# A change to a kernel

A Trainium2 kernel in raw Bass. Each change is traced through the code before it is run; then its result is given, and at the end why.

## The inputs

From the reference program:

~~~python
kernel_name = 'mk_adaln_ffn_d1_seqx_r4_4272a4'
~~~

The reference program's inputs, by name, type and shape:

~~~text
x: float32 [128, 64, 1024]
cond_128: float32 [128, 128]
L0_cond_W0: float32 [128, 128]
L0_cond_b0: float32 [128]
L0_cond_W1: float32 [128, 128]
L0_cond_b1: float32 [128]
L0_cond_W2: float32 [128, 8]
L0_cond_b2: float32 [8]
L0_cond_weight: float32 [8, 64, 64, 1]
L0_cond_bias_k: float32 [8, 64]
L0_ffn_router_weight: float32 [64, 1024]
L0_ffn_router_bias: float32 [64]
L0_ffn_expert_bias: float32 [64, 1024]
~~~

## The kernel

This version passes the check below.

~~~python
import concourse.bass as bass
from concourse import mybir
from contextlib import ExitStack
import itertools
FP32 = mybir.dt.float32
ALU = mybir.AluOpType
ACT = mybir.ActivationFunctionType
AX = mybir.AxisListType
P = 128
B, C, H = 128, 64, 1024
K = 8
NE = 64
TOP = 8
D = 128
PAIR = P // C
NJ = B // PAIR
GT = 4
NG = NJ // GT
TILE = P * H
HC = H // P
BANK = 512
HH = H // BANK
UNITS = GT * HH
CU = BANK // P
OS = 8
GS = C // OS
SLOTS = 2 * GT
STEADY = 4
STEPS = 9
def adaln_ffn_kernel(nc, x, cond, w0, b0, w1, b1, w2, b2, weight, bias_k, router, router_bias, expert_bias, out):
    x_tiles = x.rearrange("b c h -> (b c) h").rearrange("(j p) h -> j p h", p=P)
    x_flat, out_flat = x.rearrange("b c h -> (b c h)"), out.rearrange("b c h -> (b c h)")
    w_koi = weight.rearrange("k o i u -> k o (i u)")
    def tile_at(flat, start):
        return flat[bass.ds(start, TILE)].rearrange("(p h) -> p h", p=P)
    ctx = ExitStack()
    with ctx:
        def sb(name, shape):
            return ctx.enter_context(nc.sbuf_tensor(name, shape, FP32))
        def bank(name):
            return ctx.enter_context(nc.psum_tensor(name, [P, BANK], FP32))
        def sem(name):
            return ctx.enter_context(nc.semaphore(name))
        x_sb = sb("x_sb", [P, SLOTS, H])
        xe_sb = sb("xe_sb", [P, GT, PAIR, H])
        xT_sb = sb("xT_sb", [P, HC, GT * P])
        out_sb = sb("out_sb", [P, GT, H])
        zT_sb = sb("zT_sb", [P, PAIR * P])
        z_sb = sb("z_sb", [P, GT + 1, NE])
        at_blocks = sb("at_blocks", [P, GT, P])
        logit_bias = sb("logit_bias", [P, GT, NE])
        logits = sb("logits", [P, GT, NE])
        shifted = sb("shifted", [P, GT, NE])
        expd = sb("expd", [P, GT, NE])
        rest = sb("rest", [P, GT, NE])
        kept = sb("kept", [P, GT, NE])
        row_max = sb("row_max", [P, GT])
        top8 = sb("top8", [P, GT, TOP])
        exp_sum = sb("exp_sum", [P, GT])
        top_sum = sb("top_sum", [P, GT])
        inv_sum = sb("inv_sum", [P, GT])
        w_sum = sb("w_sum", [P, GT])
        out_bias = sb("out_bias", [P, 2, GT])
        mix = sb("mix", [P, GT, C + NE])
        mixT_sb = sb("mixT_sb", [P, GT, P])
        aT_all = sb("aT_all", [P, NJ, C])
        aT_top = sb("aT_top", [C, NJ, PAIR, C])
        ab_all = sb("ab_all", [P, NJ])
        rT_sb = sb("rT_sb", [P, HC, NE])
        r_sum = sb("r_sum", [P, NE])
        rb_sb = sb("rb_sb", [P, NE])
        ident = sb("ident", [P, P])
        ones = sb("ones", [P, P])
        own_half = sb("own_half", [P, PAIR])
        own_slice = sb("own_slice", [P, OS])
        cond_sb = sb("cond_sb", [B, D])
        condT_sb = sb("condT_sb", [D, B])
        w0_sb, w1_sb, w2_sb = sb("w0_sb", [D, D]), sb("w1_sb", [D, D]), sb("w2_sb", [D, K])
        b0_sb, b1_sb, b2_sb = sb("b0_sb", [D, 1]), sb("b1_sb", [D, 1]), sb("b2_sb", [B, K])
        h1T_sb, h2T_sb = sb("h1T_sb", [D, B]), sb("h2T_sb", [D, B])
        att_logits, att_shifted, att_exp = sb("att_logits", [B, K]), sb("att_shifted", [B, K]), sb("att_exp", [B, K])
        att_max, att_total, att_inv = sb("att_max", [B, 1]), sb("att_total", [B, 1]), sb("att_inv", [B, 1])
        att_wide = sb("att_wide", [B, PAIR, K, OS])
        att_diag = sb("att_diag", [P, OS, NJ])
        router_sb = sb("router_sb", [NE, H])
        w_rows = sb("w_rows", [P, GS, PAIR, C])
        bias_rows = sb("bias_rows", [P, PAIR, C])
        xT_ps = [bank("xT_ps0"), bank("xT_ps1")]
        out_ps = [bank("out_ps0"), bank("out_ps1")]
        zT_ps, z_ps, logit_ps, mixT_ps = bank("zT_ps"), bank("z_ps"), bank("logit_ps"), bank("mixT_ps")
        condT_ps, h1_ps, h2_ps, att_ps = mixT_ps[:, 0:B], mixT_ps[:, B:2 * B], mixT_ps[:, 2 * B:3 * B], mixT_ps[:, 3 * B:3 * B + K]
        rT_ps, r_sum_ps = z_ps[:, 0:HC * NE], out_ps[0][:, 0:NE]
        attT_ps, ab_ps = logit_ps[:, 0:B], logit_ps[:, B:B + NJ]
        net_loaded = [sem(f"net_loaded{layer}") for layer in range(3)]
        mats_loaded = sem("mats_loaded")
        router_loaded = sem("router_loaded")
        experts_loaded = sem("experts_loaded")
        x_loaded = [sem(f"x_loaded{s}") for s in range(SLOTS)]
        stored = [sem(f"stored{k}") for k in range(GT)]
        consts_set = sem("consts_set")
        zeros_set = sem("zeros_set")
        net_pe = sem("net_pe")
        net_act = sem("net_act")
        net_dve = sem("net_dve")
        rT_done, rT_kept = sem("rT_done"), sem("rT_kept")
        r_sum_done, r_sum_kept = sem("r_sum_done"), sem("r_sum_kept")
        dve_consts = sem("dve_consts")
        ab_done, ab_kept = sem("ab_done"), sem("ab_kept")
        aT_done = sem("aT_done")
        aT_kept_act, aT_kept_dve = sem("aT_kept_act"), sem("aT_kept_dve")
        aT_top_ready = sem("aT_top_ready")
        xT_done, xT_kept = sem("xT_done"), sem("xT_kept")
        zT_done, zT_kept = sem("zT_done"), sem("zT_kept")
        z_done, z_kept = sem("z_done"), sem("z_kept")
        logits_done = sem("logits_done")
        blocks_ready, logit_bias_ready = sem("blocks_ready"), sem("logit_bias_ready")
        shifted_ready, exp_ready = sem("shifted_ready"), sem("exp_ready")
        mix_ready, mixT_done, mixT_scaled = sem("mix_ready"), sem("mixT_done"), sem("mixT_scaled")
        out_bias_ready = sem("out_bias_ready")
        mixT_x_ready, mixT_e_ready = sem("mixT_x_ready"), sem("mixT_e_ready")
        chain = sem("chain")
        logit_bias_scaled = sem("logit_bias_scaled")
        xe_ready = sem("xe_ready")
        out_done = sem("out_done")
        out_kept = sem("out_kept")
        def iterations(eng, body, first=1, last=NG):
            for g in range(first, STEADY):
                body(g, g % 2)
            with eng.Fori(0, (last - STEADY) // 2) as n:
                for parity in range(2):
                    body(2 * n + (STEADY + parity), parity, n)
            for g in range(last, NG + 2):
                body(g, g % 2)
        def loads(g, parity, n, older=0):
            return (g - older) // 2 + 1 if n is None else n + STEADY // 2 + 1 - (older if parity == 0 else 0)
        def stages(g, n):
            return (True, True, True) if n is not None else (g < NG, 1 <= g <= NG, 2 <= g)
        def aT_slice(s):
            return aT_all[:].rearrange("p j (a s) -> p a j s", s=GS)[:, :, :, s]
        block = ctx.enter_context(nc.Block())
        @block.sync
        def _(sp):
            def load_x(s):
                sp.dma_start(x_sb[:, s, :], x_tiles[s]).then_inc(x_loaded[s], 16)
            load_x(0)
            sp.dma_start(router_sb[:], router).then_inc(router_loaded, 16)
            sp.dma_start(rb_sb[:], router_bias.partition_broadcast(P)).then_inc(router_loaded, 16)
            for s in range(1, SLOTS):
                load_x(s)
            for k in range(GT):
                for p in range(PAIR):
                    sp.dma_start(xe_sb[C:P, k, p, :], expert_bias).then_inc(experts_loaded, 16)
            def early(value):
                register = sp.alloc_register(f"early{next(names)}")
                sp.reg_mov(register, value)
                return sp.snap(register, min_val=0, max_val=UNITS * NG)
            names = itertools.count()
            def body(g, parity, n=None):
                transposing, _, putting_out = stages(g, n)
                load_at = [GT * TILE * (g + 1) + TILE * k for k in range(GT)]
                store_at = [GT * TILE * (g - 2) + TILE * k for k in range(GT)]
                slot_free = [GT * (g - 1) + k + 1 for k in range(GT)]
                kept = [UNITS * (g - 2) + HH * (k + 1) for k in range(GT)]
                if n is not None:
                    kept = [early(v) for v in kept]
                for k in range(GT):
                    if n is not None or (transposing and 1 <= g <= NG - 2):
                        s = (1 - parity) * GT + k
                        sp.wait_ge(xe_ready, slot_free[k])
                        sp.dma_start(x_sb[:, s, :], tile_at(x_flat, load_at[k])).then_inc(x_loaded[s], 16)
                    if putting_out:
                        sp.wait_ge(out_kept, kept[k])
                        sp.dma_start(tile_at(out_flat, store_at[k]), out_sb[:, k, :]).then_inc(stored[k], 16)
            iterations(sp, body, last=NG - 2)
            for k in range(GT):
                sp.wait_ge(stored[k], 16 * NG)
        @block.gpsimd
        def _(pool):
            pool.memset(ident[:], 0.0).then_inc(consts_set, 1)
            pool.wait_ge(consts_set, 1)
            pool.affine_select(out=ident[:], in_=ident[:], compare_op=ALU.not_equal, fill=1.0, base=0,
                               pattern=[[-1, P]], channel_multiplier=1).then_inc(consts_set, 1)
            pool.memset(ones[:], 1.0).then_inc(consts_set, 1)
            pool.wait_ge(r_sum_kept, 1)
            pool.wait_ge(router_loaded, 32)
            pool.wait_ge(ab_kept, 1)
            pool.wait_ge(aT_kept_act, GS // 2)
            pool.wait_ge(aT_kept_dve, GS // 2)
            pool.wait_ge(dve_consts, 2)
            def body(g, parity, n=None):
                _, routing, _ = stages(g, n)
                if not routing:
                    return
                q = g - 1
                if n is not None or q >= 1:
                    pool.wait_ge(logits_done, q)
                pool.tensor_tensor(at_blocks[:].rearrange("p k (a c) -> p k a c", a=PAIR),
                                   aT_all[:, bass.ds(GT * q, GT), :].unsqueeze(2).to_broadcast([P, GT, PAIR, C]),
                                   own_half[:].unsqueeze(1).unsqueeze(3).to_broadcast([P, GT, PAIR, C]),
                                   ALU.mult).then_inc(blocks_ready, 1)
                if n is not None or q >= 1:
                    pool.wait_ge(shifted_ready, q)
                pool.tensor_tensor(logit_bias[:], ab_all[:, bass.ds(GT * q, GT)].unsqueeze(2).to_broadcast([P, GT, NE]),
                                   r_sum[:].unsqueeze(1).to_broadcast([P, GT, NE]), ALU.mult).then_inc(logit_bias_scaled, 1)
                pool.wait_ge(logit_bias_scaled, q + 1)
                pool.tensor_tensor(logit_bias[:], logit_bias[:], rb_sb[:].unsqueeze(1).to_broadcast([P, GT, NE]),
                                   ALU.add).then_inc(logit_bias_ready, 1)
            iterations(pool, body)
        @block.scalar
        def _(act):
            act.dma_start(cond_sb[:], cond).then_inc(net_loaded[0], 16)
            act.dma_start(w0_sb[:], w0).then_inc(net_loaded[0], 16)
            act.dma_start(b0_sb[:], b0.unsqueeze(1)).then_inc(net_loaded[0], 16)
            act.dma_start(w1_sb[:], w1).then_inc(net_loaded[1], 16)
            act.dma_start(b1_sb[:], b1.unsqueeze(1)).then_inc(net_loaded[1], 16)
            act.dma_start(w2_sb[:], w2).then_inc(net_loaded[2], 16)
            act.dma_start(b2_sb[:], b2.partition_broadcast(B)).then_inc(net_loaded[2], 16)
            act.wait_ge(zeros_set, 1)
            for p in range(PAIR):
                rows = slice(C * p, C * p + C)
                act.dma_start(w_rows[rows, :, p, :], w_koi.rearrange("k (s g) i -> (k s) g i", g=GS)).then_inc(mats_loaded, 16)
                act.dma_start(bias_rows[rows, p, :],
                              bias_k.unsqueeze(1).to_broadcast([K, OS, C])).then_inc(mats_loaded, 16)
            def keep_xT(g, u):
                act.wait_ge(xT_done, UNITS * g + u + 1)
                k, h = u // HH, u % HH
                nc.scalar.activation(xT_sb[:, CU * h:CU * h + CU, P * k:P * k + P],
                                     xT_ps[h][:].rearrange("p (c t) -> p c t", c=CU), ACT.Copy).then_inc(xT_kept, 1)
            def keep_out(g, parity, u, n):
                q, k, h = g - 2, u // HH, u % HH
                if h == 0 and (n is not None or q >= 1):
                    act.wait_ge(stored[k], 16 * q)
                if u == 0:
                    act.wait_ge(out_bias_ready, q + 1)
                act.wait_ge(out_done, UNITS * q + u + 1)
                nc.scalar.activation(out_sb[:, k, BANK * h:BANK * h + BANK], out_ps[h][:], ACT.Identity,
                                     bias=out_bias[:, parity, k:k + 1]).then_inc(out_kept, 1)
            def keep_z(g):
                act.wait_ge(z_done, g)
                nc.scalar.activation(z_sb[:, 0:GT, :], z_ps[:, 0:GT * NE].rearrange("p (m e) -> p m e", m=GT),
                                     ACT.Copy).then_inc(z_kept, 1)
            def body(g, parity, n=None):
                transposing, routing, putting_out = stages(g, n)
                if routing:
                    act.wait_ge(zT_done, g)
                    nc.scalar.activation(zT_sb[:], zT_ps[:, 0:PAIR * P], ACT.Copy).then_inc(zT_kept, 1)
                    if not transposing:
                        keep_z(g)
                for u in range(UNITS + 1):
                    if transposing and u < UNITS:
                        keep_xT(g, u)
                    if routing and transposing and u == 1:
                        keep_z(g)
                    if putting_out and u >= 1:
                        keep_out(g, parity, u - 1, n)
                    if routing and u == 3:
                        act.wait_ge(shifted_ready, g)
                        nc.scalar.activation(expd[:], shifted[:], ACT.Exp).then_inc(exp_ready, 1)
                if routing:
                    act.wait_ge(mixT_done, g)
                    nc.scalar.activation(mixT_sb[C:P], mixT_ps[C:P, :].rearrange("p (k t) -> p k t", k=GT),
                                         ACT.Copy).then_inc(mixT_e_ready, 1)
            act.wait_ge(net_pe, 1)
            nc.scalar.activation(condT_sb[:], condT_ps, ACT.Copy).then_inc(net_act, 1)
            act.wait_ge(net_loaded[0], 48)
            act.wait_ge(net_pe, 2)
            nc.scalar.activation(h1T_sb[:], h1_ps, ACT.Gelu, bias=b0_sb[:, 0:1]).then_inc(net_act, 1)
            act.wait_ge(net_loaded[1], 32)
            act.wait_ge(net_pe, 3)
            nc.scalar.activation(h2T_sb[:], h2_ps, ACT.Gelu, bias=b1_sb[:, 0:1]).then_inc(net_act, 1)
            for u in range(0, 2):
                keep_xT(0, u)
            act.wait_ge(net_dve, 3)
            nc.scalar.activation(att_exp[:], att_shifted[:], ACT.Exp).then_inc(net_act, 1)
            for u in range(2, UNITS):
                keep_xT(0, u)
            for s in range(0, GS, 2):
                act.wait_ge(aT_done, s + 1)
                nc.scalar.activation(aT_slice(s), out_ps[0][:].rearrange("p (a j) -> p a j", a=OS),
                                     ACT.Copy).then_inc(aT_kept_act, 1)
            iterations(act, body)
        @block.vector
        def _(dve):
            for p in range(PAIR):
                rows = slice(C * p, C * p + C)
                nc.vector.memset(bias_rows[rows, 1 - p, :], 0.0)
                last = nc.vector.memset(w_rows[rows, :, 1 - p, :], 0.0)
            last.then_inc(zeros_set, 1)
            nc.vector.memset(z_sb[:, GT, :], 0.0).then_inc(zeros_set, 1)
            dve.wait_ge(consts_set, 2)
            nc.vector.tensor_reduce(own_slice[:], ident[:].rearrange("p (q s) -> p s q", s=OS), AX.X, ALU.add).then_inc(dve_consts, 1)
            nc.vector.tensor_reduce(own_half[:], ident[:].rearrange("p (a c) -> p a c", a=PAIR), AX.X, ALU.add).then_inc(dve_consts, 1)
            dve.wait_ge(rT_done, 1)
            nc.vector.tensor_copy(rT_sb[:], rT_ps.rearrange("p (c e) -> p c e", c=HC)).then_inc(rT_kept, 1)
            dve.wait_ge(net_loaded[2], 32)
            dve.wait_ge(net_pe, 4)
            nc.vector.tensor_tensor(att_logits[:], att_ps, b2_sb[:], ALU.add).then_inc(net_dve, 1)
            dve.wait_ge(net_dve, 1)
            nc.vector.tensor_reduce(att_max[:], att_logits[:], AX.X, ALU.max).then_inc(net_dve, 1)
            dve.wait_ge(net_dve, 2)
            nc.vector.tensor_scalar(att_shifted[:], att_logits[:], att_max[:, 0:1], None, ALU.subtract).then_inc(net_dve, 1)
            dve.wait_ge(net_act, 4)
            nc.vector.tensor_reduce(att_total[:], att_exp[:], AX.X, ALU.add).then_inc(net_dve, 1)
            dve.wait_ge(net_dve, 4)
            nc.vector.reciprocal(att_inv[:], att_total[:]).then_inc(net_dve, 1)
            dve.wait_ge(net_dve, 5)
            nc.vector.tensor_scalar(att_wide[:].rearrange("b p k s -> b p (k s)").rearrange("b p (k s) -> b p k s", k=K),
                                    att_exp[:].unsqueeze(1).unsqueeze(3).to_broadcast([B, PAIR, K, OS]),
                                    att_inv[:, 0:1], None, ALU.mult).then_inc(net_dve, 1)
            dve.wait_ge(dve_consts, 1)
            dve.wait_ge(net_pe, 5)
            for p in range(PAIR):
                rows = slice(C * p, C * p + C)
                mine = attT_ps[rows].rearrange("r (j p) -> r p j", p=PAIR)[:, p, :]
                nc.vector.tensor_tensor(att_diag[rows], mine.unsqueeze(1).to_broadcast([C, OS, NJ]),
                                        own_slice[rows].unsqueeze(2).to_broadcast([C, OS, NJ]), ALU.mult).then_inc(net_dve, 1)
            dve.wait_ge(ab_done, 1)
            nc.vector.tensor_copy(ab_all[:], ab_ps).then_inc(ab_kept, 1)
            dve.wait_ge(r_sum_done, 1)
            nc.vector.tensor_copy(r_sum[:], r_sum_ps).then_inc(r_sum_kept, 1)
            for s in range(1, GS, 2):
                dve.wait_ge(aT_done, s + 1)
                nc.vector.tensor_copy(aT_slice(s), out_ps[1][:].rearrange("p (a j) -> p a j", a=OS)).then_inc(aT_kept_dve, 1)
            dve.wait_ge(aT_kept_act, GS // 2)
            dve.wait_ge(aT_kept_dve, GS // 2)
            for p in range(PAIR):
                nc.vector.tensor_copy(aT_top[:, :, p, :], aT_all[C * p:C * p + C]).then_inc(aT_top_ready, 1)
            dve.wait_ge(aT_top_ready, PAIR)
            dve.wait_ge(ab_kept, 1)
            def body(g, parity, n=None):
                _, routing, _ = stages(g, n)
                q = g - 1
                if not routing:
                    return
                def step(m):
                    dve.wait_ge(chain, STEPS * q + m)
                def copy_x(k):
                    s = (1 - parity) * GT + k
                    dve.wait_ge(x_loaded[s], 16 * loads(g, parity, n, older=1))
                    if n is not None or g >= 2:
                        dve.wait_ge(out_done, UNITS * (g - 2) + HH * (k + 1))
                    for p in range(PAIR):
                        last = nc.vector.tensor_copy(xe_sb[0:C, k, p, :], x_sb[C * p:C * p + C, s, :])
                    last.then_inc(xe_ready, 1)
                dve.wait_ge(logit_bias_ready, q + 1)
                dve.wait_ge(logits_done, q + 1)
                nc.vector.tensor_tensor(logits[:], logit_ps[:].rearrange("p (k n) -> p k n", k=GT)[:, :, 0:NE],
                                        logit_bias[:], ALU.add).then_inc(chain, 1)
                step(1)
                nc.vector.tensor_reduce(row_max[:], logits[:], AX.X, ALU.max).then_inc(chain, 1)
                step(2)
                nc.vector.tensor_tensor(shifted[:], logits[:], row_max[:].unsqueeze(2).to_broadcast([P, GT, NE]),
                                        ALU.subtract).then_inc(shifted_ready, 1)
                copy_x(0)
                dve.wait_ge(exp_ready, q + 1)
                nc.vector.tensor_reduce(exp_sum[:], expd[:], AX.X, ALU.add).then_inc(chain, 1)
                for k in range(GT):
                    last = nc.vector.max(top8[:, k, :], expd[:, k, :])
                last.then_inc(chain, 1)
                step(3)
                nc.vector.reciprocal(inv_sum[:], exp_sum[:]).then_inc(chain, 1)
                step(4)
                nc.vector.tensor_reduce(top_sum[:], top8[:], AX.X, ALU.add).then_inc(chain, 1)
                for k in range(GT):
                    last = nc.vector.match_replace(rest[:, k, :], top8[:, k, :], expd[:, k, :], 0.0)
                last.then_inc(chain, 1)
                step(6)
                nc.vector.tensor_tensor(w_sum[:], top_sum[:], inv_sum[:], ALU.mult).then_inc(chain, 1)
                step(7)
                nc.vector.tensor_tensor(kept[:], expd[:], rest[:], ALU.subtract).then_inc(chain, 1)
                if n is not None or q >= 1:
                    dve.wait_ge(mixT_done, q)
                step(8)
                nc.vector.tensor_copy(mix[:, :, 0:C], w_sum[:].unsqueeze(2).to_broadcast([P, GT, C]))
                nc.vector.tensor_tensor(out_bias[:, 1 - parity, :], w_sum[:], ab_all[:, bass.ds(GT * q, GT)],
                                        ALU.mult).then_inc(out_bias_ready, 1)
                step(9)
                nc.vector.tensor_tensor(mix[:, :, C:C + NE], kept[:], inv_sum[:].unsqueeze(2).to_broadcast([P, GT, NE]),
                                        ALU.mult).then_inc(mix_ready, 1)
                for k in range(1, GT):
                    copy_x(k)
                dve.wait_ge(mixT_done, q + 1)
                nc.vector.tensor_tensor(mixT_sb[0:C].rearrange("p k (a o) -> p (k a) o", a=PAIR),
                                        mixT_ps[0:C, :].rearrange("p (k o) -> p k o", k=GT * PAIR),
                                        aT_top[:, bass.ds(GT * q, GT), :, :].rearrange("p k a o -> p (k a) o"),
                                        ALU.mult).then_inc(mixT_scaled, 1)
                dve.wait_ge(mixT_scaled, q + 1)
                nc.vector.tensor_tensor(mixT_sb[0:C].rearrange("p k (a o) -> p (k a) o", a=PAIR),
                                        mixT_sb[0:C].rearrange("p k (a o) -> p (k a) o", a=PAIR),
                                        ident[0:C, 0:C].unsqueeze(1).to_broadcast([C, GT * PAIR, C]),
                                        ALU.add).then_inc(mixT_x_ready, 1)
            iterations(dve, body)
        @block.tensor
        def _(pe):
            def transpose_x(g, parity, u, x_loads, n=None):
                k, h = u // HH, u % HH
                if h == 0:
                    pe.wait_ge(x_loaded[parity * GT + k], 16 * x_loads)
                if n is not None or UNITS * g + u >= HH:
                    pe.wait_ge(xT_kept, UNITS * g + u - HH + 1)
                for c in range(CU):
                    last = nc.tensor.transpose(xT_ps[h][:, P * c:P * c + P],
                                               x_sb[:, parity * GT + k, P * (CU * h + c):P * (CU * h + c + 1)], ident[:])
                last.then_inc(xT_done, 1)
            def make_zT(g, chunks):
                pe.wait_ge(xT_kept, UNITS * g + UNITS)
                for c in chunks:
                    for s in range(2):
                        last = nc.tensor.matmul(zT_ps[NE * s:NE * s + NE, 0:PAIR * P], rT_sb[:, c, :],
                                                xT_sb[:, c, PAIR * P * s:PAIR * P * (s + 1)], start=(c == 0), stop=(c == HC - 1))
                if c == HC - 1:
                    last.then_inc(zT_done, 1)
            def make_z(g):
                pe.wait_ge(zT_kept, g)
                for m in range(2):
                    last = nc.tensor.transpose(z_ps[:, P * m:P * m + P], zT_sb[:, P * m:P * m + P], ident[:])
                last.then_inc(z_done, 1)
            def make_logits(g):
                pe.wait_ge(blocks_ready, g)
                pe.wait_ge(z_kept, g)
                for k in range(GT):
                    m = 2 * (k % 2) + k // 2
                    last = nc.tensor.matmul(logit_ps[:, P * k:P * k + P], at_blocks[:, k, :],
                                            z_sb[:, m:m + 2, :].rearrange("p m e -> p (m e)"), start=True, stop=True)
                last.then_inc(logits_done, 1)
            def make_mixT(g):
                pe.wait_ge(mix_ready, g)
                for k in range(GT):
                    last = nc.tensor.transpose(mixT_ps[:, P * k:P * k + P], mix[:, k, :], ident[:])
                last.then_inc(mixT_done, 1)
            def make_out(g, u, n):
                q, k, h = g - 2, u // HH, u % HH
                if u == 0:
                    pe.wait_ge(mixT_x_ready, q + 1)
                    pe.wait_ge(mixT_e_ready, q + 1)
                if h == 0:
                    pe.wait_ge(xe_ready, GT * q + k + 1)
                if n is not None or UNITS * q + u >= HH:
                    pe.wait_ge(out_kept, UNITS * q + u - HH + 1)
                for p in range(PAIR):
                    last = nc.tensor.matmul(out_ps[h][C * p:C * p + C, :], mixT_sb[:, k, C * p:C * p + C],
                                            xe_sb[:, k, p, BANK * h:BANK * h + BANK], start=True, stop=True)
                last.then_inc(out_done, 1)
            def body(g, parity, n=None):
                transposing, routing, putting_out = stages(g, n)
                x_loads = loads(g, parity, n)
                if routing and not transposing:
                    make_z(g)
                    make_logits(g)
                for u in range(UNITS + 1):
                    if transposing and u < UNITS:
                        transpose_x(g, parity, u, x_loads, n)
                    if routing and transposing and u == 1:
                        make_z(g)
                    if putting_out and u >= 1:
                        make_out(g, u - 1, n)
                    if routing and transposing and u == 2:
                        make_logits(g)
                if transposing:
                    make_zT(g, range(0, HC // 2))
                if routing:
                    make_mixT(g)
                if transposing:
                    make_zT(g, range(HC // 2, HC))
            pe.wait_ge(consts_set, 2)
            pe.wait_ge(net_loaded[0], 48)
            nc.tensor.transpose(condT_ps, cond_sb[:], ident[:]).then_inc(net_pe, 1)
            pe.wait_ge(net_act, 1)
            nc.tensor.matmul(h1_ps, w0_sb[:], condT_sb[:], start=True, stop=True).then_inc(net_pe, 1)
            pe.wait_ge(router_loaded, 32)
            for c in range(HC):
                last = nc.tensor.transpose(rT_ps[:, NE * c:NE * c + NE], router_sb[:, P * c:P * c + P], ident[0:NE, 0:NE])
            last.then_inc(rT_done, 1)
            pe.wait_ge(net_loaded[1], 32)
            pe.wait_ge(net_act, 2)
            nc.tensor.matmul(h2_ps, w1_sb[:], h1T_sb[:], start=True, stop=True).then_inc(net_pe, 1)
            for u in range(0, 2):
                transpose_x(0, 0, u, 1)
            pe.wait_ge(net_loaded[2], 32)
            pe.wait_ge(net_act, 3)
            nc.tensor.matmul(att_ps, h2T_sb[:], w2_sb[:], start=True, stop=True).then_inc(net_pe, 1)
            for u in range(2, 6):
                transpose_x(0, 0, u, 1)
            pe.wait_ge(net_dve, 6)
            nc.tensor.transpose(attT_ps, att_wide[:].rearrange("b p k s -> b (p k s)"), ident[:]).then_inc(net_pe, 1)
            for u in range(6, UNITS):
                transpose_x(0, 0, u, 1)
            pe.wait_ge(net_dve, 8)
            pe.wait_ge(mats_loaded, 16 * 2 * PAIR)
            nc.tensor.matmul(ab_ps, bias_rows[:].rearrange("p a o -> p (a o)"), att_diag[:, 0, :], start=True, stop=True).then_inc(ab_done, 1)
            pe.wait_ge(rT_kept, 1)
            pe.wait_ge(consts_set, 3)
            for c in range(HC):
                last = nc.tensor.matmul(r_sum_ps, ones[:], rT_sb[:, c, :], start=(c == 0), stop=(c == HC - 1))
            last.then_inc(r_sum_done, 1)
            pe.wait_ge(r_sum_kept, 1)
            for s in range(GS):
                if s >= 2:
                    pe.wait_ge((aT_kept_act, aT_kept_dve)[s % 2], s // 2)
                nc.tensor.matmul(out_ps[s % 2][:], w_rows[:, s, :, :].rearrange("p a i -> p (a i)"),
                                 att_diag[:].rearrange("p a j -> p (a j)"), start=True, stop=True).then_inc(aT_done, 1)
            make_zT(0, range(HC))
            pe.wait_ge(aT_kept_act, GS // 2)
            pe.wait_ge(aT_kept_dve, GS // 2)
            pe.wait_ge(zeros_set, 2)
            pe.wait_ge(experts_loaded, 16 * GT * PAIR)
            iterations(pe, body)
_INS = ['x', 'cond_128', 'L0_cond_W0', 'L0_cond_b0', 'L0_cond_W1', 'L0_cond_b1', 'L0_cond_W2', 'L0_cond_b2',
        'L0_cond_weight', 'L0_cond_bias_k', 'L0_ffn_router_weight', 'L0_ffn_router_bias', 'L0_ffn_expert_bias']
_OUTS = [((B, C, H), 'float32')]
def kernel(**inputs):
    import numpy as _np
    import concourse.bacc as _bacc
    from concourse import mybir as _mybir
    from concourse.bass_utils import run_bass_kernel_spmd as _run
    nc = _bacc.Bacc("TRN2", target_bir_lowering=False, num_devices=1)
    arrays, args = {}, []
    for name in _INS:
        a = _np.ascontiguousarray(inputs[name])
        arrays[f"in_{name}_dram"] = a
        args.append(nc.dram_tensor(f"in_{name}_dram", a.shape, _mybir.dt.from_np(a.dtype), kind="ExternalInput").ap())
    for i, (shape, dtype) in enumerate(_OUTS):
        dt = _mybir.dt.from_np(_np.dtype(dtype))
        args.append(nc.dram_tensor(f"out_{i}_dram", shape, dt, kind="ExternalOutput").ap())
    adaln_ffn_kernel(nc, *args)
    r = _run(nc, [arrays], core_ids=[0])
    got = tuple(r.results[0][f"out_{i}_dram"] for i in range(len(_OUTS)))
    return got[0]
~~~

## The check

Each version is built for the chip and then run in the instruction-level simulator with its race detector on. The run must end, and the outputs must be finite and agree with the reference within bounds. A version can fail by a data race, a semaphore race, a deadlock, NaN or inf, wrong values, a read of memory that it has not written, or a refusal by the build. The simulator fills memory that was never written with NaN and refuses most reads of bytes that still belong to an earlier tile.

## Change 1, to the kernel above

~~~diff
--- before.py
+++ after.py
@@ -71,6 +71,7 @@
         rb_sb = sb("rb_sb", [P, NE])
         ident = sb("ident", [P, P])
         ones = sb("ones", [P, P])
+        act_warm = sb("act_warm", [P, 1])
         own_half = sb("own_half", [P, PAIR])
         own_slice = sb("own_slice", [P, OS])
         cond_sb = sb("cond_sb", [B, D])
@@ -142,7 +143,14 @@
         def _(sp):
             def load_x(s):
                 sp.dma_start(x_sb[:, s, :], x_tiles[s]).then_inc(x_loaded[s], 16)
+            sp.dma_start(cond_sb[:], cond).then_inc(net_loaded[0], 16)
+            sp.dma_start(w0_sb[:], w0).then_inc(net_loaded[0], 16)
+            sp.dma_start(b0_sb[:], b0.unsqueeze(1)).then_inc(net_loaded[0], 16)
             load_x(0)
+            sp.dma_start(w1_sb[:], w1).then_inc(net_loaded[1], 16)
+            sp.dma_start(b1_sb[:], b1.unsqueeze(1)).then_inc(net_loaded[1], 16)
+            sp.dma_start(w2_sb[:], w2).then_inc(net_loaded[2], 16)
+            sp.dma_start(b2_sb[:], b2.partition_broadcast(B)).then_inc(net_loaded[2], 16)
             sp.dma_start(router_sb[:], router).then_inc(router_loaded, 16)
             sp.dma_start(rb_sb[:], router_bias.partition_broadcast(P)).then_inc(router_loaded, 16)
             for s in range(1, SLOTS):
@@ -169,11 +177,17 @@
                         sp.wait_ge(xe_ready, slot_free[k])
                         sp.dma_start(x_sb[:, s, :], tile_at(x_flat, load_at[k])).then_inc(x_loaded[s], 16)
                     if putting_out:
+                        if n is None and g == NG + 1 and k == GT - 1:
+                            halves = tile_at(out_flat, store_at[k]).rearrange("p (h n) -> h p n", h=HH)
+                            for h in range(HH):
+                                sp.wait_ge(out_kept, kept[k] - HH + h + 1)
+                                sp.dma_start(halves[h], out_sb[:, k, BANK * h:BANK * h + BANK]).then_inc(stored[k], 16)
+                            continue
                         sp.wait_ge(out_kept, kept[k])
                         sp.dma_start(tile_at(out_flat, store_at[k]), out_sb[:, k, :]).then_inc(stored[k], 16)
             iterations(sp, body, last=NG - 2)
             for k in range(GT):
-                sp.wait_ge(stored[k], 16 * NG)
+                sp.wait_ge(stored[k], 16 * (NG + (HH - 1 if k == GT - 1 else 0)))
         @block.gpsimd
         def _(pool):
             pool.memset(ident[:], 0.0).then_inc(consts_set, 1)
@@ -181,6 +195,12 @@
             pool.affine_select(out=ident[:], in_=ident[:], compare_op=ALU.not_equal, fill=1.0, base=0,
                                pattern=[[-1, P]], channel_multiplier=1).then_inc(consts_set, 1)
             pool.memset(ones[:], 1.0).then_inc(consts_set, 1)
+            pool.wait_ge(zeros_set, 1)
+            for p in range(PAIR):
+                rows = slice(C * p, C * p + C)
+                pool.dma_start(w_rows[rows, :, p, :], w_koi.rearrange("k (s g) i -> (k s) g i", g=GS)).then_inc(mats_loaded, 16)
+                pool.dma_start(bias_rows[rows, p, :],
+                               bias_k.unsqueeze(1).to_broadcast([K, OS, C])).then_inc(mats_loaded, 16)
             pool.wait_ge(r_sum_kept, 1)
             pool.wait_ge(router_loaded, 32)
             pool.wait_ge(ab_kept, 1)
@@ -208,19 +228,6 @@
             iterations(pool, body)
         @block.scalar
         def _(act):
-            act.dma_start(cond_sb[:], cond).then_inc(net_loaded[0], 16)
-            act.dma_start(w0_sb[:], w0).then_inc(net_loaded[0], 16)
-            act.dma_start(b0_sb[:], b0.unsqueeze(1)).then_inc(net_loaded[0], 16)
-            act.dma_start(w1_sb[:], w1).then_inc(net_loaded[1], 16)
-            act.dma_start(b1_sb[:], b1.unsqueeze(1)).then_inc(net_loaded[1], 16)
-            act.dma_start(w2_sb[:], w2).then_inc(net_loaded[2], 16)
-            act.dma_start(b2_sb[:], b2.partition_broadcast(B)).then_inc(net_loaded[2], 16)
-            act.wait_ge(zeros_set, 1)
-            for p in range(PAIR):
-                rows = slice(C * p, C * p + C)
-                act.dma_start(w_rows[rows, :, p, :], w_koi.rearrange("k (s g) i -> (k s) g i", g=GS)).then_inc(mats_loaded, 16)
-                act.dma_start(bias_rows[rows, p, :],
-                              bias_k.unsqueeze(1).to_broadcast([K, OS, C])).then_inc(mats_loaded, 16)
             def keep_xT(g, u):
                 act.wait_ge(xT_done, UNITS * g + u + 1)
                 k, h = u // HH, u % HH
@@ -239,11 +246,20 @@
                 act.wait_ge(z_done, g)
                 nc.scalar.activation(z_sb[:, 0:GT, :], z_ps[:, 0:GT * NE].rearrange("p (m e) -> p m e", m=GT),
                                      ACT.Copy).then_inc(z_kept, 1)
+            def keep_zT(g):
+                act.wait_ge(zT_done, g)
+                nc.scalar.activation(zT_sb[:], zT_ps[:, 0:PAIR * P], ACT.Copy).then_inc(zT_kept, 1)
+            def exponentials(g):
+                act.wait_ge(shifted_ready, g)
+                nc.scalar.activation(expd[:], shifted[:], ACT.Exp).then_inc(exp_ready, 1)
+            def keep_mixT(g):
+                act.wait_ge(mixT_done, g)
+                nc.scalar.activation(mixT_sb[C:P], mixT_ps[C:P, :].rearrange("p (k t) -> p k t", k=GT),
+                                     ACT.Copy).then_inc(mixT_e_ready, 1)
             def body(g, parity, n=None):
                 transposing, routing, putting_out = stages(g, n)
                 if routing:
-                    act.wait_ge(zT_done, g)
-                    nc.scalar.activation(zT_sb[:], zT_ps[:, 0:PAIR * P], ACT.Copy).then_inc(zT_kept, 1)
+                    keep_zT(g)
                     if not transposing:
                         keep_z(g)
                 for u in range(UNITS + 1):
@@ -254,31 +270,38 @@
                     if putting_out and u >= 1:
                         keep_out(g, parity, u - 1, n)
                     if routing and u == 3:
-                        act.wait_ge(shifted_ready, g)
-                        nc.scalar.activation(expd[:], shifted[:], ACT.Exp).then_inc(exp_ready, 1)
-                if routing:
-                    act.wait_ge(mixT_done, g)
-                    nc.scalar.activation(mixT_sb[C:P], mixT_ps[C:P, :].rearrange("p (k t) -> p k t", k=GT),
-                                         ACT.Copy).then_inc(mixT_e_ready, 1)
+                        exponentials(g)
+                    if routing and not transposing and u == UNITS - 1:
+                        keep_mixT(g)
+                if routing and transposing:
+                    keep_mixT(g)
+            act.wait_ge(consts_set, 3)
+            nc.scalar.activation(act_warm[:], ones[:, 0:1], ACT.Gelu)
             act.wait_ge(net_pe, 1)
             nc.scalar.activation(condT_sb[:], condT_ps, ACT.Copy).then_inc(net_act, 1)
             act.wait_ge(net_loaded[0], 48)
             act.wait_ge(net_pe, 2)
             nc.scalar.activation(h1T_sb[:], h1_ps, ACT.Gelu, bias=b0_sb[:, 0:1]).then_inc(net_act, 1)
+            for u in range(0, 2):
+                keep_xT(0, u)
             act.wait_ge(net_loaded[1], 32)
             act.wait_ge(net_pe, 3)
             nc.scalar.activation(h2T_sb[:], h2_ps, ACT.Gelu, bias=b1_sb[:, 0:1]).then_inc(net_act, 1)
-            for u in range(0, 2):
-                keep_xT(0, u)
             act.wait_ge(net_dve, 3)
             nc.scalar.activation(att_exp[:], att_shifted[:], ACT.Exp).then_inc(net_act, 1)
             for u in range(2, UNITS):
                 keep_xT(0, u)
-            for s in range(0, GS, 2):
-                act.wait_ge(aT_done, s + 1)
-                nc.scalar.activation(aT_slice(s), out_ps[0][:].rearrange("p (a j) -> p a j", a=OS),
-                                     ACT.Copy).then_inc(aT_kept_act, 1)
-            iterations(act, body)
+            keep_zT(1)
+            for u in range(UNITS):
+                keep_xT(1, u)
+                if u % 2 == 0:
+                    act.wait_ge(aT_done, u + 1)
+                    nc.scalar.activation(aT_slice(u), out_ps[0][:].rearrange("p (a j) -> p a j", a=OS),
+                                         ACT.Copy).then_inc(aT_kept_act, 1)
+            keep_z(1)
+            exponentials(1)
+            keep_mixT(1)
+            iterations(act, body, first=2)
         @block.vector
         def _(dve):
             for p in range(PAIR):
@@ -307,6 +330,8 @@
             nc.vector.tensor_scalar(att_wide[:].rearrange("b p k s -> b p (k s)").rearrange("b p (k s) -> b p k s", k=K),
                                     att_exp[:].unsqueeze(1).unsqueeze(3).to_broadcast([B, PAIR, K, OS]),
                                     att_inv[:, 0:1], None, ALU.mult).then_inc(net_dve, 1)
+            dve.wait_ge(r_sum_done, 1)
+            nc.vector.tensor_copy(r_sum[:], r_sum_ps).then_inc(r_sum_kept, 1)
             dve.wait_ge(dve_consts, 1)
             dve.wait_ge(net_pe, 5)
             for p in range(PAIR):
@@ -316,19 +341,19 @@
                                         own_slice[rows].unsqueeze(2).to_broadcast([C, OS, NJ]), ALU.mult).then_inc(net_dve, 1)
             dve.wait_ge(ab_done, 1)
             nc.vector.tensor_copy(ab_all[:], ab_ps).then_inc(ab_kept, 1)
-            dve.wait_ge(r_sum_done, 1)
-            nc.vector.tensor_copy(r_sum[:], r_sum_ps).then_inc(r_sum_kept, 1)
             for s in range(1, GS, 2):
                 dve.wait_ge(aT_done, s + 1)
                 nc.vector.tensor_copy(aT_slice(s), out_ps[1][:].rearrange("p (a j) -> p a j", a=OS)).then_inc(aT_kept_dve, 1)
-            dve.wait_ge(aT_kept_act, GS // 2)
-            dve.wait_ge(aT_kept_dve, GS // 2)
-            for p in range(PAIR):
-                nc.vector.tensor_copy(aT_top[:, :, p, :], aT_all[C * p:C * p + C]).then_inc(aT_top_ready, 1)
-            dve.wait_ge(aT_top_ready, PAIR)
+                dve.wait_ge(aT_kept_act, s // 2 + 1)
+                dve.wait_ge(aT_kept_dve, s // 2 + 1)
+                for p in range(PAIR):
+                    nc.vector.tensor_copy(aT_top[:, :, p, :].rearrange("i j (a s) -> i j a s", s=GS)[:, :, :, s - 1:s + 1],
+                                          aT_all[C * p:C * p + C].rearrange("i j (a s) -> i j a s", s=GS)[:, :, :, s - 1:s + 1]
+                                          ).then_inc(aT_top_ready, 1)
+            dve.wait_ge(aT_top_ready, PAIR * GS // 2)
             dve.wait_ge(ab_kept, 1)
             def body(g, parity, n=None):
-                _, routing, _ = stages(g, n)
+                transposing, routing, putting_out = stages(g, n)
                 q = g - 1
                 if not routing:
                     return
@@ -351,7 +376,9 @@
                 step(2)
                 nc.vector.tensor_tensor(shifted[:], logits[:], row_max[:].unsqueeze(2).to_broadcast([P, GT, NE]),
                                         ALU.subtract).then_inc(shifted_ready, 1)
-                copy_x(0)
+                steady = transposing and putting_out
+                if steady:
+                    copy_x(0)
                 dve.wait_ge(exp_ready, q + 1)
                 nc.vector.tensor_reduce(exp_sum[:], expd[:], AX.X, ALU.add).then_inc(chain, 1)
                 for k in range(GT):
@@ -377,8 +404,10 @@
                 step(9)
                 nc.vector.tensor_tensor(mix[:, :, C:C + NE], kept[:], inv_sum[:].unsqueeze(2).to_broadcast([P, GT, NE]),
                                         ALU.mult).then_inc(mix_ready, 1)
-                for k in range(1, GT):
+                for k in range(1, GT) if steady else range(0, GT - 1):
                     copy_x(k)
+                if n is None and g == 1:
+                    copy_x(GT - 1)
                 dve.wait_ge(mixT_done, q + 1)
                 nc.vector.tensor_tensor(mixT_sb[0:C].rearrange("p k (a o) -> p (k a) o", a=PAIR),
                                         mixT_ps[0:C, :].rearrange("p (k o) -> p k o", k=GT * PAIR),
@@ -389,6 +418,8 @@
                                         mixT_sb[0:C].rearrange("p k (a o) -> p (k a) o", a=PAIR),
                                         ident[0:C, 0:C].unsqueeze(1).to_broadcast([C, GT * PAIR, C]),
                                         ALU.add).then_inc(mixT_x_ready, 1)
+                if not steady and not (n is None and g == 1):
+                    copy_x(GT - 1)
             iterations(dve, body)
         @block.tensor
         def _(pe):
@@ -452,59 +483,65 @@
                         transpose_x(g, parity, u, x_loads, n)
                     if routing and transposing and u == 1:
                         make_z(g)
+                    if routing and transposing and u == 3:
+                        make_logits(g)
+                    if routing and not transposing and u == UNITS:
+                        make_mixT(g)
                     if putting_out and u >= 1:
                         make_out(g, u - 1, n)
-                    if routing and transposing and u == 2:
-                        make_logits(g)
                 if transposing:
                     make_zT(g, range(0, HC // 2))
-                if routing:
-                    make_mixT(g)
-                if transposing:
+                    if routing:
+                        make_mixT(g)
                     make_zT(g, range(HC // 2, HC))
             pe.wait_ge(consts_set, 2)
             pe.wait_ge(net_loaded[0], 48)
             nc.tensor.transpose(condT_ps, cond_sb[:], ident[:]).then_inc(net_pe, 1)
             pe.wait_ge(net_act, 1)
             nc.tensor.matmul(h1_ps, w0_sb[:], condT_sb[:], start=True, stop=True).then_inc(net_pe, 1)
+            for u in range(0, 2):
+                transpose_x(0, 0, u, 1)
+            pe.wait_ge(net_loaded[1], 32)
+            pe.wait_ge(net_act, 2)
+            nc.tensor.matmul(h2_ps, w1_sb[:], h1T_sb[:], start=True, stop=True).then_inc(net_pe, 1)
             pe.wait_ge(router_loaded, 32)
             for c in range(HC):
                 last = nc.tensor.transpose(rT_ps[:, NE * c:NE * c + NE], router_sb[:, P * c:P * c + P], ident[0:NE, 0:NE])
             last.then_inc(rT_done, 1)
-            pe.wait_ge(net_loaded[1], 32)
-            pe.wait_ge(net_act, 2)
-            nc.tensor.matmul(h2_ps, w1_sb[:], h1T_sb[:], start=True, stop=True).then_inc(net_pe, 1)
-            for u in range(0, 2):
-                transpose_x(0, 0, u, 1)
             pe.wait_ge(net_loaded[2], 32)
             pe.wait_ge(net_act, 3)
             nc.tensor.matmul(att_ps, h2T_sb[:], w2_sb[:], start=True, stop=True).then_inc(net_pe, 1)
-            for u in range(2, 6):
+            for u in range(2, 4):
                 transpose_x(0, 0, u, 1)
-            pe.wait_ge(net_dve, 6)
-            nc.tensor.transpose(attT_ps, att_wide[:].rearrange("b p k s -> b (p k s)"), ident[:]).then_inc(net_pe, 1)
-            for u in range(6, UNITS):
-                transpose_x(0, 0, u, 1)
-            pe.wait_ge(net_dve, 8)
-            pe.wait_ge(mats_loaded, 16 * 2 * PAIR)
-            nc.tensor.matmul(ab_ps, bias_rows[:].rearrange("p a o -> p (a o)"), att_diag[:, 0, :], start=True, stop=True).then_inc(ab_done, 1)
             pe.wait_ge(rT_kept, 1)
             pe.wait_ge(consts_set, 3)
             for c in range(HC):
                 last = nc.tensor.matmul(r_sum_ps, ones[:], rT_sb[:, c, :], start=(c == 0), stop=(c == HC - 1))
             last.then_inc(r_sum_done, 1)
+            pe.wait_ge(net_dve, 6)
+            nc.tensor.transpose(attT_ps, att_wide[:].rearrange("b p k s -> b (p k s)"), ident[:]).then_inc(net_pe, 1)
+            for u in range(4, UNITS):
+                transpose_x(0, 0, u, 1)
+            make_zT(0, range(HC))
+            pe.wait_ge(net_dve, 8)
+            pe.wait_ge(mats_loaded, 16 * 2 * PAIR)
+            nc.tensor.matmul(ab_ps, bias_rows[:].rearrange("p a o -> p (a o)"), att_diag[:, 0, :], start=True, stop=True).then_inc(ab_done, 1)
             pe.wait_ge(r_sum_kept, 1)
             for s in range(GS):
+                transpose_x(1, 1, s, 1)
                 if s >= 2:
                     pe.wait_ge((aT_kept_act, aT_kept_dve)[s % 2], s // 2)
                 nc.tensor.matmul(out_ps[s % 2][:], w_rows[:, s, :, :].rearrange("p a i -> p (a i)"),
                                  att_diag[:].rearrange("p a j -> p (a j)"), start=True, stop=True).then_inc(aT_done, 1)
-            make_zT(0, range(HC))
+            make_z(1)
             pe.wait_ge(aT_kept_act, GS // 2)
             pe.wait_ge(aT_kept_dve, GS // 2)
             pe.wait_ge(zeros_set, 2)
+            make_logits(1)
+            make_zT(1, range(HC))
+            make_mixT(1)
             pe.wait_ge(experts_loaded, 16 * GT * PAIR)
-            iterations(pe, body)
+            iterations(pe, body, first=2)
 _INS = ['x', 'cond_128', 'L0_cond_W0', 'L0_cond_b0', 'L0_cond_W1', 'L0_cond_b1', 'L0_cond_W2', 'L0_cond_b2',
         'L0_cond_weight', 'L0_cond_bias_k', 'L0_ffn_router_weight', 'L0_ffn_router_bias', 'L0_ffn_expert_bias']
 _OUTS = [((B, C, H), 'float32')]
~~~

### Trace

1. Hunks in order.
   - New `act_warm` [P,1].
   - The seven conditioning loads move from the ACT queue to SP (`net_loaded[0..2]`).
   - SP stores the last tile in two halves (`stored[3]`), with the final wait raised.
   - Pool issues the `w_rows`/`bias_rows` DMAs (`mats_loaded`) after `zeros_set`.
   - ACT gets helpers `keep_zT`, `exponentials`, `keep_mixT`. When not transposing, `keep_mixT` runs at `u == UNITS - 1`. There is a warm Gelu, and group 1 moves into the prologue.
   - DVE keeps `r_sum` earlier, copies `aT_top` by slices, and reorders `copy_x` by `steady`.
   - PE: `make_logits` at u==3, `make_mixT` at `u == UNITS` before the last `make_out` when not transposing, a new prologue order, and `first=2`.

2. `act_warm`: ACT waits `consts_set` 3. Pool increments it by memset, affine_select and the `ones` memset, so `ones` is written before it is read. Nothing reads `act_warm`. It takes 4 bytes per partition, and the large buffers (x 32 KiB, xe 32, aT_top 32, three of 16) leave room.

3. Conditioning loads: three DMAs give `net_loaded[0]` 48, two each give 32 on the others. PE and ACT wait for exactly the full totals, so no partial count is used.

4. Split store: at g=17, k=3, `kept[3]` = 8*15+2*4 = 128. The halves wait 127 and 128, which are units 6 and 7 of q=15, whose columns are 0:512 and 512:1024. `stored[3]` receives 15 full stores plus two, 17*16 = 272, and the wait is 16*(16+1) = 272. The `keep_out` waits stop at 16*15. Agreed.

5. Pool DMAs: does the memset of the zero blocks precede them? `pool.wait_ge(zeros_set, 1)` is met after the last `w_rows` memset, and the DMA blocks (`[rows, p]`) are disjoint from the zeroed ones (`[rows, 1 - p]`). Four DMAs give 64, and PE waits 16*2*2 = 64. Plain DMA from the Pool queue is a legal path.

6. Prologue deadlock question.
   - PE: condT, h1, x units 0,1, then h2 on `net_act` 2. ACT: condT, h1T, keep 0,1, then h2T on `net_pe` 3. No cycle.
   - rT goes into `z_ps`, then att on `net_act` 3, then units 2,3 needing `xT_kept` 1,2, both already given.
   - r_sum needs `rT_kept`, which DVE gives before the att work.
   - attT needs `net_dve` 6, reached through `net_act` 4, and ACT issues that after `net_dve` 3.
   - DVE then waits `r_sum_done`, issued earlier on PE than attT. It closes.

7. Bank reuse in the prologue. `out_ps[0]` holds r_sum until `pe.wait_ge(r_sum_kept, 1)`, ahead of the aT matmuls. `logit_ps` holds attT, and ab is written only after `net_dve` 8. `make_logits(1)` waits `blocks_ready` 1, which Pool gives only after `ab_kept`. `z_ps` is overwritten by `make_z(1)` after the `rT_kept` wait.

8. aT loop with group 1 transposes. At s=0 PE waits `xT_kept` 7, at s=1 8, at s=2 9. ACT writes `xT_sb` for group 1 only after `keep_zT(1)`, which waits `zT_done` 1, so `make_zT(0)` has finished reading. At s=2 PE waits `aT_kept_act` 1, given after `keep_xT(1,0)` and `aT_done` 1. At s=7 PE waits `xT_kept` 14 and `aT_kept_dve` 3; ACT's `keep_xT(1,5)` gives 14. No cycle.

9. `aT_top` slices: at s=1 DVE waits `aT_kept_act` 1 and `aT_kept_dve` 1, then copies columns a*8+0 and a*8+1. At s=7 it waits 4 and 4 and copies 6,7. All eight columns per a are covered, and increments are 4*2 = 8 = `PAIR * GS // 2`. ACT may write later slices meanwhile, at different bytes.

10. Rest of group 1: `make_z(1)` waits `zT_kept` 1, so `make_zT(1)` may overwrite `zT_ps`. It waits `xT_kept` 16. DVE at g=1 copies all four tiles before the `mixT_done` wait, with no `out_done` wait, so `xe_ready` reaches 4 and PE at g=2 can start. SP's reload at g=1 waits those counts.

11. Steady trip, g=6: `make_logits` precedes `make_out` unit 2. ACT at u=3 does keep_out unit 2, then the exponentials. DVE `copy_x(0)` waits `out_done` 8*4+2, units 0,1, issued earlier on PE. `make_mixT` follows all eight `make_out` calls here, so `mixT_done` also says that every reader of the old `mixT_sb` is complete: the Trainium skill states that matmuls start and complete in program order.

12. g=16: transposing is 16<16, false; routing and putting_out are true. PE at u=8 now does `make_mixT(g)` first, then `make_out(g, 7)`. Unit 7 reads `mixT_sb[:, 3, ...]` holding q=14. Does anything keep the writers of `mixT_sb` behind that read?
   - ACT: at u=7, after `keep_out` unit 6, `keep_mixT(16)` waits only `mixT_done` 16 and writes `mixT_sb[C:P]` for all four k. Its last `out_done` wait was 8*14+7 = 119; unit 7 makes it 120.
   - DVE: `copy_x(0..2)` wait at most `out_done` 8*14+6 = 118, then `mixT_done` 16, then the multiply writes `mixT_sb[0:C]` for all k. `copy_x(3)`, which does wait 120, comes after both `mixT_sb` writes.
   - PE: `mixT_done` 16 is incremented by the last transpose, ahead of unit 7's two matmuls. Unit 7 then waits only `out_kept` 8*14+6 = 118, which says nothing of ACT or DVE writes to `mixT_sb`.
   So neither write is ordered against unit 7's read, on partitions 64:128 from ACT and 0:64 from DVE. In the old order unit 7 stood before the transposes, and `mixT_done` covered it.

13. Is a hang met at g=16? `mix_ready` 16 precedes DVE's `copy_x(0)`, so `make_mixT` proceeds, unit 7 follows, and `copy_x(3)` gets 120. At g=17 `make_out` waits `xe_ready` 64 and `mixT_x_ready` 16, both reachable. No deadlock.

14. Weighing: counts, prologue, bank reuse and the split store hold. The g=16 write of `mixT_sb` against unit 7's read is unordered on every schedule, whatever timing makes of the values, and the simulator's detector should report it. Wrong values in tile 4*14+3 = 59 would be only a possible consequence. The forecast is a data race on `mixT_sb` in the first drain iteration.

Verdict before the run: it fails with a data race (chance of passing: 5 in 100).

### Result

The version failed with a data race.

~~~text
RaceCondition: Single-core race (core 0)
WRITE(mixT_sb) without proper synchronization with prior op READ(mixT_sb) which is PE instruction #1197, but this WRITE is only synchronized with PE instructions through #1196.
Prior Instruction I-2043 :  PE Matmult wait:S[out_kept]>=118 out=[dt.float32@out_ps1_set:[[512, 64], [1, 512]]] in=[dt.float32@xe_sb_set+6656:[[8192, 128], [1, 512]], dt.float32@mixT_sb_set+384:[[512, 128], [1, 64]]] start_tensor_calc=True stop_tensor_calc=True tile_size=(128, 64) tile_position=(0, 0) 
Current Instruction I-1273 : DVE TensorTensor wait:S[mixT_done]>=16 out=[dt.float32@mixT_sb_set:[[512, 64], [1, 512]]] in=[dt.float32@mixT_ps_set:[[512, 64], [1, 512]], dt.float32@aT_top_set+7680:[[8192, 64], [1, 512]]] op=AluOpType.mult  update:S[mixT_scaled]++1
Prior Instruction Traceback:
  File 
~~~

## Trying a fix

Step 12 found this: PE #1197, waiting `out_kept` 118, reads `mixT_sb` at +384 for unit 7; DVE's multiply waits only `mixT_done` 16, proving #1196. Both writers need `out_done` 120; added waits keep `make_mixT` early, and ACT has the same slip. The traceback is cut.

~~~diff
--- before.py
+++ after.py
@@ -273,4 +273,5 @@
                         exponentials(g)
                     if routing and not transposing and u == UNITS - 1:
+                        act.wait_ge(out_done, UNITS * (g - 1))
                         keep_mixT(g)
                 if routing and transposing:
@@ -410,4 +411,6 @@
                     copy_x(GT - 1)
                 dve.wait_ge(mixT_done, q + 1)
+                if not transposing:
+                    dve.wait_ge(out_done, UNITS * q)
                 nc.vector.tensor_tensor(mixT_sb[0:C].rearrange("p k (a o) -> p (k a) o", a=PAIR),
                                         mixT_ps[0:C, :].rearrange("p (k o) -> p k o", k=GT * PAIR),
~~~

At g=16 both waits are 8*15 = 120, the increment of unit 7's last matmul, so both halves of `mixT_sb` are written after the read. PE reaches unit 7 with `out_kept` 118, given by ACT before its new wait, so no cycle forms; the transposes need only `mix_ready`. Trips with `transposing` true keep their waits. The remaining risk is a second fault in the prologue or the split store. Chance of passing: 90 in 100.

The patched version passed the check.

The run confirms that with both waits the race is gone and the program ends with agreeing values; the patched version was not run on a chip. It does not show the ACT wait to be needed, since no run tested either hunk alone. The patch cures the fault: `make_mixT` stays early, and given up is the overlap of the two `mixT_sb` writes with unit 7 at g=16. Moving `copy_x(GT - 1)`, which waits `out_done` 120 at g=16, before DVE's multiply could serve for DVE's half; ACT's write would still need its own wait.

## Why change 1 failed

The rule that decides the case comes from the Trainium skill's architecture page: engines run in parallel and are ordered only through semaphores, so unsynced access to the same memory is a real hazard. A semaphore raised ahead of a read on the same engine says nothing of that read. In the old kernel all `make_out` units stood before `make_mixT`, so `mixT_done` covered every read of the old `mixT_sb`. A chip could read new weights for tile 59; not run.

The trace in hindsight. The forecast was right. Step 12 decided it, with the counts that both writers reach and the one that they lack. The message bears out the DVE half only. Step 12's ACT write was named by no message; it rests on the code, and the patched version puts an `out_done` 120 wait before it as well. The patched version also supports the closed doubts of steps 4, 6 to 9 and 13, since it keeps the split store, the prologue and the slice copies and runs to the end.

To carry over. When a change moves a producer ahead of the last reader on the same engine, recheck every other engine that used the producer's semaphore as proof that the reader was finished, above all in first and drain iterations where the order differs from the steady loop.
